# A change to a kernel

A Trainium2 kernel in Tile. Each change is traced through the code before it is run; then its result is given, and at the end why.

## The inputs

From the reference program:

~~~python
kernel_name = 'mk_gnn_preln_d1_gnn_r8_719f78'
~~~

The reference program's inputs, by name, type and shape:

~~~text
x: float32 [12500, 128]
src: int32 [212500]
dst: int32 [212500]
edge_attr_128: float32 [212500, 128]
edge_weight1: float32 [212500, 1]
L0_gnn_Wq: float32 [128, 128]
L0_gnn_bq: float32 [128]
L0_gnn_Wk: float32 [128, 128]
L0_gnn_bk: float32 [128]
L0_gnn_Wv: float32 [128, 128]
L0_gnn_bv: float32 [128]
L0_gnn_Wo: float32 [128, 128]
L0_gnn_bo: float32 [128]
L0_gnn_lam: float32 []
~~~

## The kernel

This version passes the check below. Parts that the changes do not touch are left out, as marked.

~~~python
from contextlib import ExitStack
import concourse.bass as bass
import concourse.tile as tile
from concourse import mybir
from concourse._compat import with_exitstack
F32 = mybir.dt.float32
BF = mybir.dt.bfloat16
I32 = mybir.dt.int32
AF = mybir.ActivationFunctionType
ALU = mybir.AluOpType
AX = mybir.AxisListType
PSUM = bass.MemoryType.PSUM
DRAM = bass.MemoryType.DRAM
HEADS = 8
DIM = 16
# ... lines 16 to 20 left out
def general_path(ctx: ExitStack, tc: tile.TileContext, x, src, dst, edge_attr,
                              edge_weight, Wq, bq, Wk, bk, Wv, bv, Wo, bo, lam, out):
    nc = tc.nc
    N, F = x.shape
    E = src.shape[0]
    P = 128
# ... lines 27 to 32 left out
    B = 4
# ... lines 34 to 52 left out
    nc.vector.tensor_scalar(ident_hi, ident, float(P), None, op0=ALU.mult)
# ... lines 54 to 57 left out
    slots = consts.tile([P, P], BF, name="slots")
    nc.gpsimd.iota(slots, pattern=[[1, P]], base=0, channel_multiplier=0,
                   allow_small_or_imprecise_dtypes=True)
# ... lines 61 to 72 left out
    for lo in range(0, NH, NPART):
# ... lines 74 to 87 left out
    with tc.tile_pool(name="wload", bufs=2) as wload, \
            tc.tile_pool(name="wps", bufs=2, space=PSUM) as wps:
# ... lines 90 to 105 left out
    with tc.tile_pool(name="prep", bufs=1) as prep:
# ... lines 107 to 120 left out
        nc.sync.dma_start(lam_sb, lam[None, :].to_broadcast([P, 1]))
        nc.gpsimd.tensor_tensor(att, weight, lam_sb.to_broadcast([P, J + 1]), op=ALU.pow)
# ... lines 123 to 135 left out
    with tc.tile_pool(name="node", bufs=2) as node, \
            tc.tile_pool(name="node_ps", bufs=2, space=PSUM) as node_ps, \
            tc.tile_pool(name="hist", bufs=4) as hist, \
            tc.tile_pool(name="hist_ps", bufs=1, space=PSUM) as hist_ps:
        for lo in range(0, NH, NPART):
# ... lines 141 to 173 left out
        nc.vector.tensor_tensor_scan(upto, degree, zeros, 0.0, op0=ALU.add, op1=ALU.add)
        before_ps = hist_ps.tile([P, 1], F32, name="before_ps")
        nc.tensor.matmul(before_ps, later, upto[:, NH - 1:NH], start=True, stop=True)
        before = hist.tile([P, 1], F32, name="before", bufs=1)
        nc.vector.tensor_copy(before, before_ps)
        nc.vector.tensor_scalar(end, upto, before, None, op0=ALU.add)
# ... lines 180 to 192 left out
    with tc.tile_pool(name="work", bufs=3) as work, \
            tc.tile_pool(name="tables", bufs=3) as tables, \
            tc.tile_pool(name="edge_ps", bufs=1, space=PSUM) as edge_ps:
        whole = edge_attr[:J * P, :].rearrange("(p j) f -> p j f", p=P)
        table = start
        for j, nb, p in groups:
            ea = work.tile([P, B, F], F32, name="ea", bufs=4)
# ... lines 200 to 203 left out
            qq = work.tile([P, B, 2, F], F32, name="qq", bufs=4)
# ... lines 205 to 209 left out
            oh_lo, oh_hi = one_hots(work, j, nb, p)
# ... lines 211 to 213 left out
            for b in range(nb):
# ... lines 215 to 217 left out
                nc.tensor.matmul(same_ps[:p, b, :p], lo_b[:p, j + b:j + b + 1].to_broadcast([p, p]),
                                 ident_b[:p, :p], start=True, stop=False)
                nc.tensor.matmul(same_ps[:p, b, :p], hi_b[:p, j + b:j + b + 1].to_broadcast([p, p]),
                                 ident_hi[:p, :p], start=False, stop=True)
            loT = work.tile([P, B, P], F32, name="loT", bufs=2)
# ... lines 223 to 225 left out
            at = work.tile([P, 2, B], F32, name="at")
            for b in range(nb):
# ... lines 228 to 230 left out
                same = work.tile([P, P], F32, name="same", bufs=2)
# ... lines 232 to 235 left out
            for b in range(nb):
                own = work.tile([P, NH], F32, name="own", bufs=2)
# ... lines 238 to 240 left out
            place = work.tile([P, B], I32, name="place")
            nc.vector.tensor_add(place[:p, :nb], at[:p, 0, :nb], at[:p, 1, :nb])
            row = to_rows(work, place[:p, :nb], [p, nb], "row")
            eT_ps = edge_ps.tile([P, B, P], F32, name="eT_ps", bufs=2)
            for b in range(nb):
                nc.tensor.transpose(eT_ps[:, b, :p], ea[:p, b, :], ident[:p, :p])
            eT = work.tile([P, B, P], F32, name="eT", bufs=2)
            nc.scalar.copy(eT[:, :nb, :p], eT_ps[:, :nb, :p])
            k_ps = edge_ps.tile([P, B, F], F32, name="k_ps", bufs=2)
            nc.tensor.matmul(k_ps[:p, :nb, :], ones[:, :p], bk_row[:, :nb, :], start=True, stop=False)
            for b in range(nb):
                nc.tensor.matmul(k_ps[:p, b, :], eT[:, b, :p], wk, start=False, stop=(b == nb - 1))
            prod = work.tile([P, B, 3, F], F32, name="prod", bufs=2)
            nc.vector.tensor_mul(prod[:p, :nb, 0:2, :], qq[:p, :nb, :, :],
                                 k_ps[:p, :nb, None, :].to_broadcast([p, nb, 2, F]))
            nc.vector.tensor_mul(prod[:p, :nb, 2, :], qq[:p, :nb, 0, :], qq[:p, :nb, 1, :])
            line = work.tile([P, B, R], F32, name="line")
            nc.vector.tensor_reduce(line[:p, :nb, :LOG],
                                    prod[:p, :nb].rearrange("p b i (h d) -> p b (i h) d", d=DIM),
                                    AX.X, ALU.add)
            nc.scalar.copy(line[:p, :nb, ATT], att[:p, j:j + nb])
            nc.scalar.copy(line[:p, :nb, DST:],
                           dst_f[:p, j:j + nb, None].to_broadcast([p, nb, R - DST]))
# ... lines 264 to 274 left out
    with tc.tile_pool(name="scan", bufs=2) as scan, \
            tc.tile_pool(name="scan_ps", bufs=2, space=PSUM) as scan_ps, \
            tc.tile_pool(name="back_ps", bufs=2, space=PSUM) as back_ps:
        last_d, last_m, last_den, last_num = None, None, None, None
        for s in range(NS):
            ls = scan.tile([P, 4, C, R], F32, name="ls", bufs=3)
            nc.sync.dma_start(ls.rearrange("p g c r -> p g (c r)"), lists[s])
            for c0 in range(0, C, NB):
# ... lines 283 to 285 left out
                for to, lo, n in ((logit, 0, R), (weight, ATT, 1), (node_id, DST, 1)):
                    nc.gpsimd.tensor_copy(
                        to.rearrange("p c (g r) -> p g c r", g=4),
                        ls[:, :, c0:c0 + NB, lo:lo + n].to_broadcast([P, 4, NB, R]))
# ... lines 290 to 310 left out
                nc.vector.tensor_tensor_scan(m[:, 1:], far, l_ps, m[:, 0:1], op0=ALU.add, op1=ALU.max)
                fall = scan.tile([P, W], F32, name="fall")
                nc.gpsimd.tensor_tensor(fall, m[:, :W], far, op=ALU.add)
# ... lines 314 to 323 left out
                nc.vector.tensor_tensor_scan(den, keep, e, 0.0 if last_den is None else last_den,
                                             op0=ALU.mult, op1=ALU.add)
                nc.vector.tensor_tensor_scan(num, keep, ew, 0.0 if last_num is None else last_num,
                                             op0=ALU.mult, op1=ALU.add)
# ... lines 328 to 338 left out
    with tc.tile_pool(name="ends", bufs=1) as ends, \
            tc.tile_pool(name="fin", bufs=2) as fin, \
            tc.tile_pool(name="fin_ps", bufs=2, space=PSUM) as fin_ps:
# ... lines 342 to 344 left out
        some = ends.tile([P, NH], F32, name="some")
        nc.vector.tensor_scalar(some, degree, 0.0, None, op0=ALU.is_gt)
        for g in range(4):
# ... lines 348 to 352 left out
            nc.vector.scalar_tensor_tensor(spot[:, g, :], e_g, -1.0, valid[:, g, :], op0=ALU.add,
                                           op1=ALU.mult)
        nc.vector.tensor_scalar(pen, valid, -1.0, FAR, op0=ALU.add, op1=ALU.mult)
        rows = to_rows(ends, spot, [P, 4, NH], "rows")
        for lo in range(0, NH, NFIN):
# ... lines 358 to 365 left out
            for g in range(4):
                m_g = st[:, :, g, 0:LOG]
                nc.vector.tensor_add(m_g, m_g,
                                     pen[:, g, part, None].to_broadcast([P, NFIN, LOG]))
# ... lines 370 to 391 left out
            nc.vector.tensor_mul(score, score,
                                 some[:, part, None].to_broadcast([P, NFIN, HEADS]))
            h = fin.tile([P, NFIN, F], F32, name="h")
            nc.vector.tensor_mul(h.rearrange("p n (h d) -> p (n h) d", d=DIM),
                                 v_sb[:, part, :].rearrange("p n (h d) -> p (n h) d", d=DIM),
                                 score.rearrange("p n h -> p (n h)")[:, :, None]
                                 .to_broadcast([P, NFIN * HEADS, DIM]))
# ... lines 399 to 420 left out
def ordered_path(ctx: ExitStack, tc: tile.TileContext, flag, x, src, dst, edge_attr, edge_weight,
                 Wq, bq, Wk, bk, Wv, bv, Wo, bo, lam, out):
    nc = tc.nc
    N, F = x.shape
    E = src.shape[0]
    P = 128
    NI = -(-N // P)
    NP = P * NI
    BE, JN = 512, 4
    NB = -(-E // BE)
    S = 5
    T = (NB + S - 1) // S
    G = T - 1
# ... lines 434 to 436 left out
    EL = E - (NB - 1) * BE
# ... lines 438 to 443 left out
    NU, CU = NI // 2, 7
# ... lines 445 to 454 left out
        of = parts_of(u)
# ... lines 456 to 473 left out
    nc.vector.tensor_reduce(third, threes, AX.X, ALU.add)
    before = consts.tile([P, 1], F32, name="before")
# ... lines 476 to 482 left out
    bv3, bk3, bo3 = [b3[:, i, None, :].to_broadcast([3, JN, F]) for i in range(3)]
# ... lines 484 to 504 left out
    def pin(inst):
        engine = str(inst.ins.engine)
        if engine in pinned:
            tc.add_manual_dep(inst.ins, pinned[engine], mybir.DependencyInfo(
                mybir.DependencyClass.NoSync, mybir.DependencyReason.DATA), reason="in order")
        pinned[engine] = inst.ins.name
        return inst
# ... lines 512 to 516 left out
    qqs, st, eas, behind, base_v = {}, {}, {}, {}, {}
    def block_rows(t):
        lo = t if t < G else t - 1
# ... lines 520 to 524 left out
        lo = t * BE
        of = bass.AP(far_d.tensor, far_d.offset + lo, [[G * BE, S], [0, H3], [1, BE + 1]])
# ... lines 527 to 531 left out
    def fetch_places(t, of=range(S)):
        if t >= G:
            return
        at, part = block_rows(t)
        if 0 in of:
            st[t]["relb"] = load.tile([K3, S, BE], BF, name="relb")
        for s in of:
            pin(nc.sync.dma_start(st[t]["relb"][:, s, :],
                                  rel_d[part].rearrange("(s b) e -> s b e", b=G)
                                  [None, s, at, :].to_broadcast([K3, BE])))
    def fetch_rows(t, of=range(S)):
# ... lines 543 to 555 left out
    def gather(g):
        if g < end:
# ... lines 558 to 567 left out
            qqs[g] = qq
# ... lines 569 to 591 left out
    with tc.tile_pool(name="prep", bufs=1) as prep, \
            tc.tile_pool(name="node", bufs=2) as node, \
            tc.tile_pool(name="prep_ps", bufs=2, space=PSUM) as prep_ps, \
            tc.tile_pool(name="node_ps", bufs=3, space=PSUM) as node_ps:
        lam_sb = prep.tile([RW, 1], F32, name="lam_sb")
        pin(nc.sync.dma_start(lam_sb, lam[None, :].to_broadcast([RW, 1])))
# ... lines 598 to 608 left out
        for lo, hi in zip(LOADS, LOADS[1:]):
            nodes_in(xq[:, 2 * lo:2 * hi, :], lo, hi - lo, nc.sync)
            if lo == 0:
                pin(nc.sync.dma_start(bq_all, bq[None, :].to_broadcast([P, F])))
# ... lines 613 to 639 left out
        with tc.If(lam_v != 0x3F800000):
            nc.gpsimd.tensor_tensor(weight, weight, lam_sb.to_broadcast([RW, RC]), op=ALU.pow)
# ... lines 642 to 650 left out
        def turn_edges(of, to, which=range(RB)):
# ... lines 652 to 662 left out
            return prep.tile([P, RC], BF, name="of", bufs=2)[:RW]
# ... lines 664 to 672 left out
        def edges_3():
# ... lines 674 to 677 left out
            for a in range(RB):
                part = rel[:, a * BE:(a + 1) * BE]
                pin(nc.vector.tensor_scalar(part, part, base_c[:, a:a + 1], 1.0, op0=ALU.subtract,
                                            op1=ALU.add))
# ... lines 682 to 688 left out
        def edges_5():
            bad = got["bad"] = prep.tile([RW, 1], F32, name="bad")
            pin(nc.vector.tensor_reduce(bad, got["step"][:, :RC], AX.X, ALU.min))
# ... lines 692 to 698 left out
        def biases():
            terms = prep.tile([1, 3, 3, F], BF, name="terms", tag="terms")
            rest = prep.tile([1, 3, F], F32, name="rest")
            pin(nc.vector.tensor_copy(terms[:, 0], b_row))
            pin(nc.vector.tensor_sub(rest, b_row, terms[:, 0]))
            pin(nc.vector.tensor_copy(terms[:, 1], rest))
            pin(nc.vector.tensor_sub(terms[:, 2], rest, terms[:, 1]))
            for i in range(3):
                pin(nc.sync.dma_start(b3[i:i + 1], terms[:, i]))
        def statistics(lo, hi):
# ... lines 709 to 713 left out
            total, apart, sq = sums3[:, 0], sums3[:, 1], sums3[:, 2]
            pin(nc.vector.tensor_add(total, stats[:, :, 1], stats[:, :, 4]))
            pin(nc.vector.tensor_sub(apart, stats[:, :, 1], stats[:, :, 4]))
            pin(nc.vector.tensor_add(sq, stats[:, :, 2], stats[:, :, 5]))
            pin(nc.vector.scalar_tensor_tensor(apart, apart, F / 4.0, apart, op0=ALU.mult,
                                               op1=ALU.mult))
            pin(nc.vector.tensor_add(sq, sq, apart))
# ... lines 721 to 742 left out
        def nodes_q(g):
            n = len(tiles_of(g))
            q_ps = node_ps.tile([P, JN, F], F32, name="q_ps")
            for b in range(n):
                pin(nc.tensor.matmul(q_ps[:, b, :], hTs[g][:, b, :], wq, start=(b == 0),
                                     stop=(b == n - 1)))
            q = xq[:, g * JN:g * JN + n, :]
            pin(nc.vector.tensor_add(q, q_ps[:, :n], bq_all[:, None, :].to_broadcast([P, n, F])))
            pin(nc.sync.dma_start(units(q_table, g * 2, n // 2, F),
                                  q.rearrange("p (u k) f -> p u (k f)", k=2)))
            del hTs[g]
        q3s = {}
        def terms_q(g):
# ... lines 756 to 762 left out
            if g > 0:
                n = len(tiles_of(g - 1))
                q = xq[:, (g - 1) * JN:(g - 1) * JN + n, :]
                q3 = q3s.pop(g - 1)
# ... lines 767 to 776 left out
        def measure(upto):
            while parts and parts[0][0] < (upto + 1) * JN:
                measured.append(statistics(*parts.pop(0)))
        def ready(upto):
            while measured and measured[0][0] < (upto + 1) * JN:
                scale(*measured.pop(0))
# ... lines 783 to 813 left out
        nc.vector.tensor_reduce(found[:, 0:1], bad_ps[:, :RW], AX.X, ALU.min)
# ... lines 815 to 822 left out
        nc.vector.tensor_reduce(found[:, 6:7], head_f[:, 1:].rearrange("o t s -> o (t s)"), AX.X, ALU.min)
        nc.vector.tensor_scalar(found[:, 6:7], found[:, 6:7], 0.5, None, op0=ALU.is_lt)
        nc.vector.tensor_sub(top_f, top_f, base_f)
        nc.vector.tensor_reduce(found[:, 1:2], top_f.rearrange("o t s -> o (t s)"), AX.X, ALU.max)
# ... lines 827 to 829 left out
        nc.vector.tensor_reduce(found[:, 2:3], halo[:, 1:S], AX.X, ALU.max)
        nc.vector.tensor_sub(halo[:, 0:S - 2], base_f[:, 1, 2:S], base_f[:, 0, 1:S - 1])
        nc.vector.tensor_scalar(halo[:, 0:S - 2], halo[:, 0:S - 2], float(W) - 0.5, None, op0=ALU.is_lt)
        nc.vector.tensor_reduce(found[:, 3:4], halo[:, 0:S - 2], AX.X, ALU.max)
        far = top_f
        nc.vector.tensor_sub(far, base_f, due)
        nc.vector.tensor_reduce(found[:, 4:5], far, AX.XY, ALU.min)
        nc.vector.tensor_scalar(found[:, 4:5], found[:, 4:5], -float(NEAR), None, op0=ALU.is_lt)
        nc.vector.tensor_reduce(found[:, 5:6], far[:, 0:2], AX.XY, ALU.max)
        nc.vector.tensor_scalar(found[:, 5:6], found[:, 5:6], float(NEAR), None, op0=ALU.is_gt)
        nc.vector.tensor_reduce(found[:, 7:8], found[:, 0:7], AX.X, ALU.max)
# ... lines 841 to 853 left out
        pin(nc.vector.tensor_scalar(den, den, 1e-30, None, op0=ALU.max))
        pin(nc.vector.reciprocal(den, den))
        pin(nc.vector.tensor_mul(num, num, den))
        pin(nc.vector.tensor_add(score, num[:, :, 0:HEADS], num[:, :, HEADS:2 * HEADS]))
        pin(nc.vector.tensor_add(score, score, num[:, :, 2 * HEADS:]))
    class Nodes:
        def __init__(self, of):
            self.of = of
            self.n = 2 * len(of)
            self.h = self.hT = None
        def load_x(self, to=None):
            self.x = fin.tile([P, JN, F], F32, name="x_in", bufs=5) if to is None else to
            for i, u in enumerate(self.of):
                unit_in(self.x[:, 2 * i:2 * i + 2, :], u)
        def load_sums(self, to=None, more=None):
            self.ab = fin.tile([P, JN, 2, 2 * H3], F32, name="ab", bufs=3) if to is None else to
            for i, u in enumerate(self.of):
                both = slice(2 * i, 2 * i + 2)
                of = parts_of(u)
                def rows(s):
                    return (sums[s][u * UN:(u + 1) * UN].rearrange("(p k) i c -> p k (i c)", p=P))
                pin(nc.sync.dma_start(self.ab[:, both].rearrange("p k i c -> p k (i c)"), rows(of[0])))
                if len(of) > 1:
                    pin(nc.scalar.dma_start(more[:, both].rearrange("p k i c -> p k (i c)"), rows(of[1])))
        def normalize(self, lo, hi):
            if lo == 0 and self.h is None:
                self.h = fin.tile([P, JN, F], F32, name="h", bufs=4)
            for b in range(lo, min(hi, self.n)):
                n = 2 * self.of[b // 2] + b % 2
                pin(nc.scalar.activation(self.h[:, b, :], self.x[:, b, :], AF.Relu,
                                         bias=shift[:, n:n + 1], scale=inv[:, n:n + 1]))
        def scores(self):
            n = self.n
            score = self.score = fin.tile([P, JN, HEADS], F32, name="score")
            scores_of(self.ab[:, :n], score[:, :n])
        def turn(self, to):
            for b in range(self.n):
                pin(nc.tensor.transpose(to[:, b, :], self.h[:, b, :], ident))
            if self.hT is None:
                self.hT = fin.tile([P, JN, P], F32, name="hT")
            pin(nc.scalar.copy(self.hT[:, :self.n], to[:, :self.n]))
        def product(self, to, bias, w):
            pin(nc.tensor.matmul(to[:, :self.n, :], ones3, bias[:, :self.n, :], start=True, stop=False))
            for b in range(self.n):
                pin(nc.tensor.matmul(to[:, b, :], self.hT[:, b, :], w, start=False,
                                     stop=(b == self.n - 1)))
        def project_v(self, to):
            self.held = to
            self.product(to, bv3, wv)
        def weigh(self, to):
            pin(nc.vector.tensor_mul(
                self.h[:, :self.n, :].rearrange("p n (h d) -> p (n h) d", d=DIM),
                to[:, :self.n, :].rearrange("p n (h d) -> p (n h) d", d=DIM),
                self.score[:, :self.n, :].rearrange("p n h -> p (n h)")[:, :, None]
                .to_broadcast([P, self.n * HEADS, DIM])))
        def project_o(self, to):
            n = self.n
            self.product(to, bo3, wo)
            o = self.h[:, :n]
            self.held = to
            pin(nc.scalar.activation(o, to[:, :n], AF.Copy, scale=SLOPE))
        def add_x(self, engine):
            n, to = self.n, self.held
            o, y = self.h[:, :n], self.x[:, :n]
            pin(nc.vector.tensor_max(o, o, to[:, :n]))
            pin(engine.tensor_add(y, o, y))
        def store(self):
            for i, u in enumerate(self.of):
                y = self.x[:, 2 * i:2 * i + 2, :].rearrange("p k f -> p (k f)")
                if u < NU - 1:
                    pin(nc.sync.dma_start(units(out, u, 1, F)[:, 0, :], y))
                else:
                    pin(nc.sync.dma_start(out[u * UN:, :].rearrange("(p k) f -> p (k f)", k=2),
                                          y[:LAST, :]))
    pairs, todo = {}, sorted((stored_at(u), u) for u in range(NU) if stored_at(u) is not None)
    for t in range(0, T - 1, 2):
        if len(todo) > 1 and todo[1][0] <= t:
            pairs[t] = Nodes([todo.pop(0)[1], todo.pop(0)[1]])
    rest = [u for _, u in todo] + [u for u in range(NU) if stored_at(u) is None]
    rest = [Nodes(rest[i:i + 2]) for i in range(0, len(rest), 2)]
# ... lines 934 to 940 stand in the diff
                d = st[g // S]["relb"][:, g % S, :]
                pin(nc.scalar.activation(d, d, AF.Abs, bias=before[:K3]))
                pin(nc.scalar.activation(oh, d, AF.Relu, bias=1.0, scale=-1.0))
        def turn(g):
            eT_ps = ps.tile([P, JN, P], F32, name="eT_ps", bufs=1)
            for j in range(JN):
                pin(nc.tensor.transpose(eT_ps[:, j, :], eas[g // S][:, g % S, j * F:(j + 1) * F], ident))
            eT = work.tile([P, JN, P], F32, name="eT", bufs=3)
# ... lines 949 to 955 stand in the diff
                                     stop=(j == JN - 1)))
# ... lines 957 to 963 stand in the diff
            qds[g] = work.tile([P, JN, F], F32, name="qd")
            pin(nc.scalar.copy(qds[g], qd_ps))
            del ohs[g]
        def logits(g):
# ... lines 968 to 981 stand in the diff
            ends_t.append(scan.tile([K4, P], BF, name=f"ends_t{i + 2}", bufs=1))
            nc.vector.memset(ends_t[-1][0:1, :], 1.0)
        def small(shape, name):
            return ps.tile(shape, F32, name=name, tag="small", bufs=3)
        l_end = scan.tile([R, HEAD], F32, name="l_end", bufs=1)
        nc.vector.memset(l_end, 0.0)
        def turn_logits(t):
            l_ps = small([R, P, JN], "l_ps")
            for j in range(JN):
                pin(nc.tensor.transpose(l_ps[:, :, j], lTs[t][:, j].rearrange("p s c -> p (s c)"),
                                        ident))
            st[t]["l"] = l_ps.rearrange("r p j -> r (p j)")
            if t == 0:
                l_few = scan.tile([R, HEAD], F32, name="l_few", bufs=1)
                pin(nc.scalar.copy(l_few, st[t]["l"][:, :HEAD]))
                pin(nc.sync.dma_start(l_end[:R - H3, :], l_few[H3:, :]))
        def logits_few():
            eT_ps = small([P, EL], "few_ps")
            pin(nc.tensor.transpose(eT_ps, few["ea"], ident[:EL, :EL]))
            eT = scan.tile([P, EL], F32, name="few_eT", bufs=1)
            pin(nc.scalar.copy(eT, eT_ps))
            k_ps = small([EL, F], "few_ps")
            pin(nc.tensor.matmul(k_ps, ones3[:, :EL], b3[:, 1, :], start=True, stop=False))
            pin(nc.tensor.matmul(k_ps, eT, wk, start=False, stop=True))
            prod = scan.tile([EL, 3, F], F32, name="few_prod", bufs=1)
            for i in range(2):
                pin(nc.vector.tensor_mul(prod[:, 2 * i, :], few["q"][:, i, :], k_ps))
            pin(nc.vector.tensor_mul(prod[:, 1, :], few["q"][:, 0, :], few["q"][:, 1, :]))
            l = scan.tile([EL, H3], F32, name="few_l", bufs=1)
            pin(nc.vector.tensor_reduce(l, prod.rearrange("p i (h d) -> p (i h) d", d=DIM), AX.X,
                                        ALU.add))
            l_ps = small([H3, EL], "few_ps")
            pin(nc.tensor.transpose(l_ps, l, ident[:EL, :EL]))
            lT = scan.tile([H3, EL], F32, name="few_lT", bufs=1)
            pin(nc.scalar.copy(lT, l_ps))
            pin(nc.sync.dma_start(l_end[R - H3:, :EL], lT))
        def scan_on(t):
            d = st[t]
            n = BE if t < G else HEAD
            u = d["u"] = scan.tile([R, BE], F32, name="u", bufs=3)
            pin(nc.vector.tensor_tensor_scan(u[:, :n], d["far"][:, :n], d["l"] if t < G else l_end,
                                             last.get("u", -FAR), op0=ALU.add, op1=ALU.max))
            last["u"] = u[:, BE - 1:]
            if t > 0:
                head = st[t - 1]["head"] = scan.tile([R, HEAD], F32, name="head")
                pin(nc.vector.tensor_tensor_scan(head[:, ::-1], d["far"][:, HEAD:0:-1],
                                                 u[:, HEAD - 1::-1], -FAR, op0=ALU.add, op1=ALU.max))
        def scan_back(t):
            d = st[t]
            if t < G:
                m = d["m"] = scan.tile([R, BE], F32, name="m")
                pin(nc.vector.tensor_tensor_scan(m[:, ::-1], d["far"][:, BE:0:-1], d["u"][:, ::-1],
                                                 d["head"][:, 0:1], op0=ALU.add, op1=ALU.max))
            else:
                head = st[t - 1]["head"]
                m = d["m"] = scan.tile([R, HEAD], F32, name="m_end", bufs=1)
                pin(nc.vector.tensor_sub(m, head, l_end))
        def turn_max(t):
            d = st[t]
            n, width = (P, BE) if t < G else (HEAD // JN, HEAD)
            m_ps = d["mT"] = small([P, JN, R], "m_ps")
            for j in range(JN):
                pin(nc.tensor.transpose(m_ps[:n, j, :], d["m"][:, j:width:JN], ident[:R, :R]))
        def powers(t):
            d = st[t]
            back = d["back"] = work.tile([P, JN, S, 2, H3], F32, name="back")
            mT = d["mT"].rearrange("p j (s c) -> p j s c", s=S)
            if t < G:
                e = back[:, :, :, 0, :]
                pin(nc.vector.tensor_sub(e, lTs[t], mT))
                pin(nc.scalar.activation(e, e, AF.Exp, scale=SCALE))
                del lTs[t]
            else:
                n = HEAD // JN
                pin(nc.scalar.activation(back[:n, :, :, 0, :], mT[:n], AF.Exp, scale=-SCALE))
        def weigh_powers(t):
            at, part = block_rows(t)
            att = att_t[:, part, :].rearrange("p (s b) j -> p j s b", b=G)[:, :, :, at:at + 1]
            back = st[t]["back"]
            n = P if t < G else HEAD // JN
            pin(nc.vector.tensor_mul(back[:n, :, :, 1, :], back[:n, :, :, 0, :],
                                     att[:n].to_broadcast([n, JN, S, H3])))
# ... lines 1064 to 1068 left out
        def show_ends(t):
            sel = st[t]["sel"] = work.tile([P, JN, S, W], F32, name="sel", bufs=3)
# ... lines 1071 to 1077 left out
        trios = [(0, (0, 1, 2)), (S - 3, (1, 2))]
        def to_rows(t):
            d = st[t]
            n = P if t < G else HEAD // JN
            w_ps = small([3 * W, 2, 3, 2 * H3], "w_ps")
            for i, (lo, _) in enumerate(trios):
                for j in range(JN):
                    pin(nc.tensor.matmul(w_ps[:, i].rearrange("p s c -> p (s c)"),
                                         d["sel"][:n, j, lo:lo + 3, :].rearrange("p s w -> p (s w)"),
                                         d["back"][:n, j, lo:lo + 3].rearrange("p s i c -> p (s i c)"),
                                         start=(i == 0 and j == 0), stop=(i == 1 and j == JN - 1)))
            rows = work.tile([3 * W, 2, 3, 2 * H3], F32, name="rows")
            pin(nc.scalar.copy(rows, w_ps))
            d["rows"] = rows
        def put_rows(t, of=range(S)):
            for i, (lo, own) in enumerate(trios):
                for k in own:
                    s = lo + k
                    if s not in of:
                        continue
                    first = 1 if t == 0 and s > 0 else 0
                    upto = 1 if t == T - 1 and s < S - 1 else W
                    pin(nc.sync.dma_start(
                        sums[s][first:NP][bass.ds(base_v[t][s], upto - first), t % 2, :],
                        st[t]["rows"][k * W + first:k * W + upto, i, k, :]))
            if S - 1 in of:
                del st[t], base_v[t]
        def later(f, t, *more):
            if 0 <= t < T:
                f(t, *more)
        def nodes_before(t, s):
            new, old = pairs.get(t - t % 2), pairs.get(t - t % 2 - 2)
            if new and t % 2 == 1 and s == 4:
                new.project_v(small([P, JN, F], "node_ps"))
            if old and t % 2 == 0 and s == 4:
                old.project_o(small([P, JN, F], "node_ps"))
        def nodes_between(t, s):
            new, old = pairs.get(t - t % 2), pairs.get(t - t % 2 - 2)
            even = t % 2 == 0
            if new and even and s == 0:
                new.load_x()
            if new and even and s == 2:
                new.normalize(0, 2)
            if new and even and s == 3:
                new.load_sums()
                new.normalize(2, 4)
            if new and not even and s == 0:
                new.scores()
            if new and not even and s == 1:
                new.turn(small([P, JN, P], "node_ps"))
            if new and not even and s == 4:
                new.weigh(new.held)
            if old and even and s == (1 if t < T else 2):
                old.turn(small([P, JN, P], "node_ps"))
            if old and even and s == 4:
                old.add_x(nc.vector)
            if old and not even and s == 0:
                old.store()
        starts = (0, 1, 3, 4, 6)
        assert len(rest) <= len(starts)
        late, turned = {}, {2: (0, 1), 5: (2, 3), 7: (4,)}
        def halves(n=2):
            return [gath.tile([P, JN, F], F32, name="qq") for _ in range(n)]
        def begin_rest(at):
            if at in turned:
                late.update(zip(turned[at], halves(len(turned[at]))))
            for r, (of, begin) in enumerate(zip(rest, starts)):
                if at == begin:
                    to, of.h = halves()
                    of.load_x(to)
                if at == begin + 2:
                    of.normalize(0, 4)
                if at == begin + 3:
                    of.hT = late[r]
                    of.turn(small([P, JN, P], "node_ps"))
            if at == LOOK - 1:
                for of in rest:
                    of.more = None
                    if any(len(parts_of(u)) > 1 for u in of.of):
                        more = gath.tile([P, JN, F], F32, name="qq").rearrange("p j f -> p (j f)")
# ... lines 1158 to 1166 stand in the diff
        fetch_places(1)
        fetch_rows(1)
        one_hots(0)
        turn(0)
        spread_q(0)
        project(0)
        turn(1)
        one_hots(1)
        one_hots(2)
        for g in range(end):
            s, t = g % S, g // S
            nodes_before(t, s)
            gather(g + LOOK)
            if s == 0:
                fetch_edges(t + 1)
            if g + 1 < end:
                spread_q(g + 1)
                behind[g + 1, 0] = pinned[products]
                project(g + 1)
                behind[g + 1, 1] = pinned[products]
            if g + 2 < end:
                turn(g + 2)
                behind[g + 1, 2] = pinned[products]
            logits(g)
            one_hots(g + 3)
            if s == 0:
                if t > 0:
                    turn_logits(t - 1)
                    scan_on(t - 1)
                later(select, t - 2)
            elif s == 1:
                later(scan_back, t - 2)
                if t == 1:
                    logits_few()
            elif s == 2:
                later(turn_max, t - 2)
                later(powers, t - 2)
            elif s == 3:
                later(show_ends, t - 2)
                later(weigh_powers, t - 2)
                fetch(t + 2)
            else:
                later(to_rows, t - 2)
            ahead, k = (t + 2, s - 3) if s > 2 else (t + 1, s + 2)
            if ahead > 1:
                fetch_rows(ahead, [k])
                fetch_places(ahead, [k])
            later(put_rows, t - 2 if s == 4 else t - 3, [(s + 1) % S])
            if t == G - 1:
                if 0 < s < 4:
                    select(G - 3 + s)
                elif s == 4:
                    for i in (G - 2, G - 1, G):
                        show_ends(i)
            behind[g + 1, 3] = pinned[products]
            nodes_between(t, s)
            begin_rest(g - (end - LOOK))
            if g < S:
                of = [u for u in range(NU) if g in parts_of(u)]
                pin(nc.scalar.dma_start(
                    sums[g][of[0] * UN:(of[0] + len(of)) * UN].rearrange(
                        "(n p) i c -> p n (i c)", p=P),
                    blank[:, None, :].to_broadcast([P, 2 * len(of), 2 * 2 * H3])))
        leaving, last_pair = pairs[G - 3], pairs[G - 1]
        leaving.store()
        put_rows(G - 3, range(1, S))
        turn_logits(G - 1)
# ... lines 1234 to 1241 stand in the diff
        scan_back(G - 1)
        turn_max(G - 1)
        scan_back(G)
        turn_max(G)
        for t in (G - 2, G - 1, G):
            powers(t)
        for t in (G - 2, G - 1, G):
            weigh_powers(t)
        last_pair.weigh(last_pair.held)
        for t in (G - 2, G - 1, G):
            to_rows(t)
# ... lines 1253 to 1260 stand in the diff
        last_pair.store()
        ab = ends_ab[:, :sum(of.n for of in rest)]
        for r, of in enumerate(rest):
            if of.more is not None:
                some = ends_ab[:, r * JN:r * JN + of.n]
                pin(nc.vector.tensor_add(some, some, of.more))
        score = scan.tile([P, len(rest) * JN, HEADS], F32, name="end_score", bufs=1)
        scores_of(ab, score[:, :ab.shape[1]])
        for r, of in enumerate(rest):
            of.score = score[:, r * JN:(r + 1) * JN]
        for r in range(len(rest) + 2):
            if r < len(rest):
                rest[r].weigh(rest[r].held)
            if 0 <= r - 1 < len(rest):
                rest[r - 1].turn(small([P, JN, P], "node_ps"))
            if 0 <= r - 2:
                rest[r - 2].project_o(small([P, JN, F], "node_ps"))
                rest[r - 2].add_x(nc.vector)
                rest[r - 2].store()
@with_exitstack
def kernel_body(ctx: ExitStack, tc: tile.TileContext, x, src, dst, edge_attr,
                              edge_weight, Wq, bq, Wk, bk, Wv, bv, Wo, bo, lam, out):
    nc = tc.nc
    given = (x, src, dst, edge_attr, edge_weight, Wq, bq, Wk, bk, Wv, bv, Wo, bo, lam, out)
    flags = ctx.enter_context(tc.tile_pool(name="flags", bufs=1))
    flag = flags.tile([1, 1], I32, name="flag")
    ordered_path(tc, flag, *given)
    other = nc.values_load(flag[0:1, 0:1], min_val=0, max_val=1)
    with tc.If(other != 0):
        general_path(tc, *given)
_INS = ['x', 'src', 'dst', 'edge_attr_128', 'edge_weight1', 'L0_gnn_Wq', 'L0_gnn_bq', 'L0_gnn_Wk',
        'L0_gnn_bk', 'L0_gnn_Wv', 'L0_gnn_bv', 'L0_gnn_Wo', 'L0_gnn_bo', 'L0_gnn_lam']
_OUTS = [((12500, 128), 'float32')]
def kernel(**inputs):
    import numpy as _np
    import concourse.bacc as _bacc
    import concourse.tile as _tile
    from concourse import mybir as _mybir
    from concourse.bass_utils import run_bass_kernel_spmd as _run
    nc = _bacc.Bacc("TRN2", target_bir_lowering=False, num_devices=1)
    arrays, args = {}, []
    for name in _INS:
        a = _np.ascontiguousarray(inputs[name])
        arrays[f"in_{name}_dram"] = a
        args.append(nc.dram_tensor(f"in_{name}_dram", a.shape, _mybir.dt.from_np(a.dtype), kind="ExternalInput").ap())
    for i, (shape, dtype) in enumerate(_OUTS):
        dt = _mybir.dt.from_np(_np.dtype(dtype))
        args.append(nc.dram_tensor(f"out_{i}_dram", shape, dt, kind="ExternalOutput").ap())
    with _tile.TileContext(nc) as tc:
        kernel_body(tc, *args)
    r = _run(nc, [arrays], core_ids=[0])
    got = tuple(r.results[0][f"out_{i}_dram"] for i in range(len(_OUTS)))
    return got[0]
~~~

## The check

Each version is built for the chip and then run in the instruction-level simulator with its race detector on. The run must end, and the outputs must be finite and agree with the reference within bounds. A version can fail by a data race, a semaphore race, a deadlock, NaN or inf, wrong values, a read of memory that it has not written, or a refusal by the build. The simulator fills memory that was never written with NaN and refuses most reads of bytes that still belong to an earlier tile. Tile gives a tile its slot at its first write; tiles of one tag take their slots in the order in which the code first writes them, while other ready work may be reordered; a deadlock over slots is found when the kernel is built. The race detector takes semaphore waits and drains, with what follows from them, as order. Queue order serves between TensorE's matmuls and transposes, except in the row-tile case below; on another engine it does not order a compute instruction's write after an earlier compute instruction's read, whatever the distance. It also counts as data races, when nothing orders them, two engines on one PSUM bank and 32-partition quadrant, reads included; two matmuls from different row tiles of one tiling mode into one bank and quadrant; and two Pool instructions in which different Q7 cores both read or both write the same 16 partitions, the cores being counted from each operand's start partition. A wait on an engine's compute instruction covers its earlier compute instructions. Most reads of SBUF or PSUM bytes last written under another tensor's name are refused, padding included.

## Change 1, to the kernel above

~~~diff
--- before.py
+++ after.py
@@ -934,7 +934,11 @@
     with tc.tile_pool(name="work", bufs=2) as work, \
             tc.tile_pool(name="scan", bufs=2) as scan, \
             tc.tile_pool(name="ps", bufs=1, space=PSUM) as ps:
-        ks, eTs, qds, q_ps, ohs, lTs = {}, {}, {}, {}, {}, {}
+        kqs, eTs, qds, ohs, lTs, prods = {}, {}, {}, {}, {}, {}
+        def bank(g, i):
+            if g not in kqs:
+                kqs[g] = ps.tile([P, 2, JN, F], F32, name="kq_ps", bufs=2)
+            return kqs[g][:, i]
         def one_hots(g):
             if g < end:
                 oh = ohs[g] = work.tile([K3, BE], BF, name="oh", bufs=5)
@@ -949,7 +953,7 @@
             pin(nc.scalar.copy(eT, eT_ps))
             eTs[g] = eT
         def project(g):
-            k_ps = ks[g] = ps.tile([P, JN, F], F32, name="k_ps", bufs=2)
+            k_ps = bank(g, 0)
             pin(nc.tensor.matmul(k_ps, ones3, bk3, start=True, stop=False))
             for j in range(JN):
                 pin(nc.tensor.matmul(k_ps[:, j, :], eTs[g][:, j, :], wk, start=False,
@@ -957,7 +961,7 @@
             del eTs[g]
         def spread_q(g):
             s, d = g % S, st[g // S]
-            qd_ps = q_ps[g] = ps.tile([P, JN, F], F32, name="qd_ps", bufs=2)
+            qd_ps = bank(g, 1)
             for j in range(JN):
                 pin(nc.tensor.matmul(qd_ps[:, j, :], ohs[g][:, j * P:(j + 1) * P],
                                      d["win"][:, s, :], start=(j == 0), stop=(j == JN - 1)))
@@ -968,14 +972,20 @@
             s, t = g % S, g // S
             if s == 0:
                 lTs[t] = scan.tile([P, JN, S, H3], F32, name="lT", bufs=4)
-            prod = work.tile([P, JN, 3, F], F32, name="prod")
-            pin(nc.vector.tensor_mul(prod[:, :, 2, :], qds[g], ks[g]))
-            pin(nc.vector.tensor_mul(prod[:, :, 1, :], qqs[g], q_ps[g]))
-            pin(nc.vector.tensor_mul(prod[:, :, 0, :], qqs[g], ks[g]))
-            pin(nc.vector.tensor_reduce(lTs[t][:, :, s, :],
-                                        prod.rearrange("p j i (h d) -> p j (i h) d", d=DIM), AX.X,
-                                        ALU.add))
-            del ks[g], qds[g], q_ps[g], qqs[g]
+            if s % 2 == 0:
+                prods[0] = work.tile([P, JN, 2, 3, F], F32, name="prod", bufs=1)
+            prod = prods[0][:, :, s % 2]
+            pin(nc.vector.tensor_mul(prod[:, :, 2, :], qds[g], kqs[g][:, 0]))
+            pin(nc.vector.tensor_mul(prod[:, :, 0:2, :],
+                                     qqs[g][:, :, None, :].to_broadcast([P, JN, 2, F]),
+                                     kqs[g].rearrange("p i j f -> p j i f")))
+            if s % 2 == 1 or s == S - 1:
+                lo = s - s % 2
+                pin(nc.vector.tensor_reduce(
+                    lTs[t][:, :, lo:s + 1, :].rearrange("p j s c -> p j (s c)"),
+                    prods[0][:, :, :s + 1 - lo].rearrange("p j s i (h d) -> p j (s i h) d", d=DIM),
+                    AX.X, ALU.add))
+            del kqs[g], qds[g], qqs[g]
         last = {}
         ends_ab = scan.tile([P, len(rest) * JN, 2, 2 * H3], F32, name="ends_ab", bufs=1)
         for i in range(2):
@@ -1158,9 +1168,16 @@
                         of.more = more[:, :of.n * 4 * H3].rearrange(
                             "p (k i c) -> p k i c", k=of.n, i=2)
                         pin(nc.gpsimd.memset(of.more, 0.0))
-        def hold(of, name):
-            of.held = ps.tile([P, JN, F], F32, name=name, bufs=1 if name == "eT_ps" else 2)
+        banks = []
+        def hold(of, apart=False):
+            if apart:
+                of.held = ps.tile([P, JN, F], F32, name="eT_ps", bufs=1)
+            else:
+                of.held = banks.pop(0)
             of.product(of.held, bv3, wv)
+        def more_banks():
+            both = ps.tile([P, 2, JN, F], F32, name="kq_ps", bufs=2)
+            banks.extend([both[:, 0], both[:, 1]])
         products = str(mybir.EngineType.PE)
         fetch_rows(0)
         fetch(1)
@@ -1234,8 +1251,9 @@
         last_pair.scores()
         last_pair.turn(small([P, JN, P], "node_ps"))
         scan_on(G - 1)
-        hold(rest[0], "eT_ps")
-        last_pair.project_v(ps.tile([P, JN, F], F32, name="k_ps", bufs=2))
+        hold(rest[0], True)
+        more_banks()
+        last_pair.project_v(banks.pop(0))
         scan_back(G - 2)
         turn_max(G - 2)
         scan_on(G)
@@ -1253,8 +1271,12 @@
             put_rows(t)
         for r, of in enumerate(rest):
             of.load_sums(ends_ab[:, r * JN:r * JN + of.n], of.more)
-        for r, name in ((1, "k_ps"), (2, "qd_ps"), (3, "qd_ps"), (4, "k_ps")):
-            hold(rest[r], name)
+        hold(rest[1])
+        more_banks()
+        for r in (2, 3):
+            hold(rest[r])
+        more_banks()
+        hold(rest[4])
         last_pair.turn(small([P, JN, P], "node_ps"))
         last_pair.project_o(small([P, JN, F], "node_ps"))
         last_pair.add_x(nc.vector)
~~~

### Trace

1. The hunks in order.
 - Hunk 1: `ks` and `q_ps` become `kqs`; `prods` is added; `bank(g, i)` gives half i of a PSUM tile `kq_ps` [P, 2, JN, F], bufs=2.
 - Hunk 2: `project` writes half 0.
 - Hunk 3: `spread_q` writes half 1.
 - Hunk 4: `logits` uses one `prod` [P, JN, 2, 3, F], bufs=1, for two values of s; two multiplies become one over both halves; the reduce runs at odd s and at s = S - 1.
 - Hunk 5: `hold` takes its target from `banks`, and `more_banks` pushes the two halves of a new `kq_ps`.
 - Hunk 6: near the end, `rest[0]` goes to `eT_ps`, one `more_banks()` follows, and `last_pair.project_v` takes half 0.
 - Hunk 7: `rest[1]` to `rest[4]` take halves, with two further `more_banks()` calls.

2. Does PSUM still fit? With JN = 4 and F = 128 fp32, one half is 4*128*4 = 2048 bytes, one bank. A `kq_ps` slot is two banks and two slots are four. Before, `k_ps` and `qd_ps` with bufs=2 each were also four. With `eT_ps` at one and `small` at three the total is eight. In SBUF, `prod` went from 2 * 6144 bytes to 1 * 12288 bytes, so nothing grows.

3. Does a `start=True` in one half harm the other? The Trainium skill's PSUM page says that the first matmul's clear covers only the 2 KiB bank holding the output. Half 0 is bytes 0 to 2047 of the slot and half 1 is bytes 2048 to 4095, so the clear by `pin(nc.tensor.matmul(k_ps, ones3, bk3, start=True, stop=False))` does not reach half 1, nor does `start=(j == 0)` in `spread_q` reach half 0. Each matmul output lies within one bank.

4. Is the merged multiply legal and right? The output `prod[:, :, 0:2, :]` is [128, 4, 2, 128]; the first input broadcasts `qqs[g]` from SBUF; the second is `kqs[g].rearrange("p i j f -> p j i f")` with element steps 128, 512 and 1. There are three free dims, the count already used by `k_ps[:p, :nb, None, :].to_broadcast([p, nb, 2, F])` in the general path. Only one tensor input is in PSUM. Index 0 gets q*k and index 1 gets q*qd, as in the removed lines; index 2 stays qd*k. The read crosses two banks, which the page on advanced details allows on trn2.

5. Can VectorE and ScalarE meet on half 1's bank? `nc.scalar.copy(qds[g], qd_ps)` reads it. The multiply `prod[:, :, 2, :]` needs `qds[g]`, so it waits on that copy, and the wide multiply is pinned behind it on VectorE. The ordering holds.

6. Reduce by hand, S = 5. At s = 0 a new tile is taken and half 0 written, with no reduce. At s = 1 half 1 is written and lo = 0, so the input is [128, 4, 2*3*8, 16] and the output is `lTs[t][:, :, 0:2, :]` as [128, 4, 48]. Steps 384, 128 and 16 merge. Values s = 2 and 3 repeat this. At s = 4 a new tile is taken, lo = 4, and `:s + 1 - lo` is 1, so the unwritten second half is not read. Every s of `lTs[t]` gets written before `turn_logits(t)`, which runs in the next t or after the loop. The line that sets `end` is left out; the tests on `t == G - 1` with `s == 4` show that the loop reaches the last s.

7. `prod` with bufs=1: the new tile at s = 2 waits for the reduce at s = 1. Both are on VectorE, and the reduce comes earlier in the pinned order. No cycle arises there.

8. `kq_ps` slots in the loop. In trip g, `spread_q(g + 1)` makes the tile of g + 1 while that of g is live; the tile of g - 1 was last read by `logits(g - 1)`, which precedes. For g = 0, tiles 0 and 1 take both slots; tile 2 in trip 1 waits for `logits(0)`. The last trip, `end - 1`, creates none. This works with two slots.

9. The tail, tile by tile. The first `more_banks()` makes tile A, and `last_pair.project_v(banks.pop(0))` takes A half 0; `banks` now holds A half 1. A takes the slot of the tile of `end - 2`, already consumed. In the later block `hold(rest[1])` pops A half 1. The next `more_banks()` makes tile B, whose slot was the tile of `end - 1`, consumed by `logits(end - 1)`. `rest[2]` and `rest[3]` take the halves of B. The third `more_banks()` makes tile C, and `hold(rest[4])` writes C half 0.

10. When may C have a slot? Two slots exist, held by A and B. A's accessors are the product and weigh of `last_pair`, and the product and weigh of `rest[1]`. B's are those of `rest[2]` and `rest[3]`. A slot frees only after all accessors of its tile. `last_pair.weigh(last_pair.held)` is earlier, but it covers half 0 only. The other read of A is `rest[r].weigh(rest[r].held)` at r = 1, in the closing loop. B needs r = 2 and r = 3, later still.

11. Can `rest[1].weigh` run before `rest[4]`'s product? Its multiply goes through `pin` on VectorE, behind `last_pair.add_x(nc.vector)`, whose `tensor_max` and `tensor_add` are pinned too. `add_x` reads `self.held`, which `project_o` set to the `small` tile written by its pinned matmuls. Those are on TensorE, pinned behind the matmuls of `hold(rest[4])`, since `self.product` pins each one and the call stands before `last_pair.turn` and `last_pair.project_o`. The ring is: the product of `rest[4]` needs A's slot, A needs `rest[1].weigh`, that needs `last_pair.add_x`, that needs `last_pair.project_o`, and that needs the product of `rest[4]`.

12. Does any printed line open the ring? `rest[4]` is indexed, and `assert len(rest) <= len(starts)` bounds the list at five, so the case exists. `pin` always adds the edge to the previous instruction of its engine. Waiting for B instead fails alike, since the weighs of `rest[2]` and `rest[3]` follow that of `rest[1]` on VectorE. The removed order gave `rest[4]` a `k_ps` slot that only `last_pair` had held, freed by its weigh; a two-bank tile ties that bank to `rest[1]`.

13. Weighing: the loop part (steps 2 to 8) shows no fault. The ring of step 11 depends on no timing, as every edge is a slot release, a data dependency or a pinned order. It would be met when the scheduler seeks a slot for C, at build time. The forecast is a deadlock over the slots of `kq_ps`.

Verdict before the run: it deadlocks (chance of passing: 3 in 100).

### Result

The version deadlocked.

~~~text
DeadlockException: Deadlock detected!
Tile kq_ps_24202 (needed by I-24203, InstMatmult from kernel.py::896) is waiting for a slot of tag 'kq_ps' (without tag= or offset=, a tile's tag is its name) of pool 'ps' (bufs=2); all of that tag's slots are held by kq_ps_24079, kq_ps_24191.
If the tiles on a line above must be live at the same time, raise bufs= for their tag or give some of them another tag.
  line 1331, in kernel: with _tile.TileContext(nc) as tc:
~~~

## Trying a fix

Step 11 found this ring: kq_ps_24202 is its tile C for rest[4]; by tile order, kq_ps_24079 and kq_ps_24191 are likely A and B. C needs a holder that finishes before last_pair.project_o; leaving A to last_pair alone supplies one, and rest[1] to rest[4] pair up.

~~~diff
--- before.py
+++ after.py
@@ -1255,4 +1255,5 @@
         more_banks()
         last_pair.project_v(banks.pop(0))
+        banks.clear()
         scan_back(G - 2)
         turn_max(G - 2)
@@ -1272,10 +1273,8 @@
         for r, of in enumerate(rest):
             of.load_sums(ends_ab[:, r * JN:r * JN + of.n], of.more)
-        hold(rest[1])
-        more_banks()
-        for r in (2, 3):
+        for r in range(1, 5):
+            if r % 2 == 1:
+                more_banks()
             hold(rest[r])
-        more_banks()
-        hold(rest[4])
         last_pair.turn(small([P, JN, P], "node_ps"))
         last_pair.project_o(small([P, JN, F], "node_ps"))
~~~

A now frees after last_pair.weigh, which the code places before every hold of rest[1] to rest[4] and which needs none of them. B serves rest[1] and rest[2], C in A's slot serves rest[3] and rest[4]. PSUM stays at eight banks, and A's second half is never read. The remaining risk is a race or value fault in the loop part that the build failure hid; steps 2 to 8 make that small. Chance of passing: 88 in 100.

The patched version passed the check.

The run confirms that the ring is gone from the build and that the whole version, loop part included, passes the check; it was not run on a chip. The patch cures the fault for the check. It gives up the use of A's second half, and it places the product of `rest[3]` behind `last_pair.weigh`, because C takes A's slot.

## Why change 1 failed

A tile's slot frees only after every instruction that reads or writes any part of the tile, and while the build orders the instructions a `pin` order can close a ring as a data dependency can. The message shows that both slots of the tag are held when a matmul asks for a third tile; the pins in the code show why neither can be freed before that matmul. Before the change, `rest[4]` asked for a one-bank `k_ps` tile, and the slot of `last_pair`'s own tile was freed by its early weigh.

On a chip. The build stops while the instructions are being ordered, so no program exists and nothing reaches a chip.

The trace in hindsight. The forecast before the change's run was right, and by the real cause: step 11 decided it, on the slot counts of steps 9 and 10.

Step 12 is false in "`pin` always adds the edge": the code has `if engine in pinned`, so the first pinned instruction of an engine gets none. The ring's edges are far later ones, so the finding stands.

Step 6 rested on the left-out line that sets `end`. The failure did not settle the loop findings of steps 3 to 8; the patched version keeps those lines and passed the check, which tested them together and none alone.

To carry over. When single-bank PSUM tiles are merged into one two-bank tile, list the last use, read or write, of each half, and check that none of those uses stands, through pins and data, behind the first write of a later tile of that tag that needs its slot.
